# A change to a kernel

A Trainium2 kernel in raw Bass. Each change is traced through the code before it is run; then its result is given, and at the end why.

## The inputs

From the reference program:

~~~python
kernel_name = 'mk_flamingo_gated_d4_seqx_r4_5fc337'
~~~

The reference program's inputs, by name, type and shape:

~~~text
x: float32 [4, 512, 512]
ctx_512: float32 [4, 512, 128]
g_xattn: float32 [4]
g_ffn: float32 [4]
L0_xattn_W_k: float32 [128, 128]
L0_xattn_b_k: float32 [128]
L0_xattn_ln_gamma: float32 [512]
L0_xattn_ln_beta: float32 [512]
L0_ffn_W_syn: float32 [2048, 512]
L0_ffn_b_syn: float32 [2048]
L0_ffn_W_out: float32 [512, 2048]
L0_ffn_b_out: float32 [512]
L0_ffn_gamma: float32 [512]
L0_ffn_beta: float32 [512]
L1_xattn_Wq: float32 [128, 128]
L1_xattn_Wk: float32 [128, 128]
L1_xattn_gamma_raw: float32 []
L1_ffn_weight: float32 [512, 512]
L1_ffn_scale_weight: float32 [512]
L1_ffn_bias: float32 [512]
L2_xattn_Wq: float32 [2048, 512]
L2_xattn_w_kc_q: float32 [16, 128, 384]
L2_xattn_w_kc_kv: float32 [16, 128, 128]
L2_xattn_W_qr: float32 [16, 384, 64]
L2_xattn_W_kr: float32 [16, 128, 64]
L2_xattn_Wo: float32 [512, 2048]
L2_ffn_select_weight: float32 [8, 512, 8]
L2_ffn_select_mean_diff: float32 [8, 512]
L2_ffn_imp_center: float32 [8]
L2_ffn_imp_slope: float32 [8]
L2_ffn_lora_update: float32 [8, 512, 8]
L2_ffn_lora_degen: float32 [8, 512, 8]
L2_ffn_bias_w: float32 [8, 512]
L2_ffn_debias_w: float32 [8, 512]
L3_xattn_Wq: float32 [512, 512]
L3_xattn_Wkv_expand: float32 [1024, 128]
L3_xattn_Wout: float32 [512, 512]
L3_ffn_gate_w: float32 [2, 512]
L3_ffn_w_gate: float32 [2, 2048, 512]
L3_ffn_w_up: float32 [2, 2048, 512]
L3_ffn_w_down: float32 [2, 512, 2048]
~~~

## The kernel

This version passes the check below. Parts that the changes do not touch are left out, as marked.

~~~python
import math
from contextlib import ExitStack
import numpy as np
import concourse.bass as bass
# ... lines 5 to 10 stand in the diff
P = 128
B, S, D, DC = 4, 512, 512, 128
TILES = B * S // P
TB = S // P
C = D // P
HID = 2048
HC = HID // P
A_WORDS = 3 * B * S + 3 * DC + 1 + 11 * S + 32
BANK = 512
LN_EPS = 1e-5
class InOrder:
    def __init__(self, eng, sem):
        self.eng, self.sem, self.base, self.n = eng, sem, 0, 0
# ... lines 24 to 27 left out
    def later(self, instruction):
        self.n += 1
        instruction.then_inc(self.sem, 1)
    def enter(self, i, per):
        outer = (self.base, self.n)
        self.base, self.n = self.base + self.n + i * per, 0
        return outer
    def leave(self, outer, turns, per):
        assert self.n == per, f"{self.sem}: {self.n} steps a turn, not {per}"
        self.base, self.n = outer[0], outer[1] + turns * per
def program(nc, inp, out, stages=8):
    ctx = ExitStack()
    with ctx:
        sems = {}
        def sem(name):
            if name not in sems:
                sems[name] = ctx.enter_context(nc.semaphore(name))
            return sems[name]
# ... lines 46 to 52 stand in the diff
        minus_half = sb("minus_half", [P, TB])
        xn = sb("xn", [P, TB, D])
        xT_hi = sb("xT_hi", [P, C, S], F32R)
        xT_lo = sb("xT_lo", [P, C, S], F32R)
        ln_stats = sb("ln_stats", [P, TB, 6])
        ln_mv = sb("ln_mv", [P, TB, 2])
        ln_var = sb("ln_var", [P, TB])
        ln_rstd = sb("ln_rstd", [P, TB])
        def mm3(pe, o, l_hi, l_lo, r_hi, r_lo, start, stop):
            pe.matmul(o, l_hi, r_hi, start=start, stop=False)
            pe.matmul(o, l_hi, r_lo, start=False, stop=False)
            return pe.matmul(o, l_lo, r_hi, start=False, stop=stop)
        def plain(eng):
            eng.sem_inc(sem("plain"), 1)
        def end_stage(eng, n):
            eng.drain().then_inc(sem("stage_done"), 1)
# ... lines 69 to 75 stand in the diff
            for j in range(TB):
                (k.later if j < TB - 1 else k)(dve.bn_aggr(ln_mv[:, j, :], ln_stats[:, j, :]))
            dve.tensor_scalar(ln_var[:, :], ln_mv[:, :, 1], LN_EPS, None, ALU.add).then_inc(sem("ln_var"), 1)
            dve.wait_ge(sem("ln_rstd"), ln_turn(s, i) + 1)
            for j in range(TB):
                dve.tensor_scalar(xn[:, j, :], X[:, i * TB + j, :], ln_mv[:, j, 0:1], ln_rstd[:, j:j + 1],
                                  ALU.subtract, ALU.mult).then_inc(sem("ln_xn"), 1)
            dve.wait_ge(sem("ln_xn"), TB * (ln_turn(s, i) + 1))
            for j in range(TB):
                dve.wait_ge(sem("ln_xT_hi"), TB * ln_turn(s, i) + j + 1)
                q = slice(j * P, (j + 1) * P)
                dve.tensor_tensor(xT_lo[:, :, q], ps[:, j, :].rearrange("p (c t) -> p c t", c=C),
                                  xT_hi[:, :, q].bitcast(F32), ALU.subtract).then_inc(sem("ln_xT"), 1)
            dve.wait_ge(sem("ln_xT"), TB * (ln_turn(s, i) + 1))
        def norm_pool(pool, s, i):
            pool.wait_ge(sem("ln_var"), ln_turn(s, i) + 1)
            pool.tensor_tensor(ln_rstd[:, :], ln_var[:, :], minus_half[:, :], ALU.pow).then_inc(sem("ln_rstd"), 1)
        def norm_tensor(pe, s, i):
            for j in range(TB):
                pe.wait_ge(sem("ln_xn"), TB * ln_turn(s, i) + j + 1)
                for c in range(C):
                    t = pe.transpose(ps[:, j, c * P:(c + 1) * P], xn[:, j, c * P:(c + 1) * P], ident[:, :])
                t.then_inc(sem("ln_xT_ps"), 1)
            pe.wait_ge(sem("ln_xT"), TB * (ln_turn(s, i) + 1))
        def norm_scalar(act, s, i):
            for j in range(TB):
                act.wait_ge(sem("ln_xT_ps"), TB * ln_turn(s, i) + j + 1)
                act.activation(xT_hi[:, :, j * P:(j + 1) * P], ps[:, j, :].rearrange("p (c t) -> p c t", c=C),
                               ACT.Copy).then_inc(sem("ln_xT_hi"), 1)
# ... lines 105 to 262 left out
        g_diag = m("g_diag", [P, TB, P])
        stack["G"].close()
# ... lines 265 to 285 stand in the diff
            sp.dma_start(tg[:, 0:4], inp["g_xattn"].partition_broadcast(P)).then_inc(sem("tg_in"), 16)
            sp.dma_start(tg[:, 4:8], inp["g_ffn"].partition_broadcast(P)).then_inc(sem("tg_in"), 16)
            for dst, src in ((a_ctxT[:, :], inp["ctxT"]), (a_wk[:, :], inp["l0_wkT"]), (a_bk[:, :], inp["l0_bk"]),
                             (a_gamma[:, :], inp["l0_gamma"].partition_broadcast(P)),
                             (a_beta[:, :], inp["l0_beta"].partition_broadcast(P))):
                sp.dma_start(dst, src).then_inc(sem("a_in"), 16)
# ... lines 292 to 317 left out
                    sp.wait_ge(sem("e_blob_used"), n + 1)
# ... lines 319 to 336 left out
                    sp.wait_ge(sem("e_ctx_used"), i + 1)
# ... lines 338 to 352 left out
            if stages > 6:
                sp.wait_ge(sem("stage_done"), 24)
                for n, src in enumerate(("l3_wqT", "l3_woT", "l3_wkvT")):
                    sp.wait_ge(sem("g_raw_used"), n)
                    dst = g_w[:, :, :] if n < 2 else g_w[:, 0:2, :].rearrange("p a n -> p (a n)")
                    sp.dma_start(dst, inp[src]).then_inc(sem("g_in"), 16)
                with sp.Fori(0, B) as i:
                    sp.wait_ge(sem("g_ctx_used"), i + 1)
# ... lines 361 to 376 stand in the diff
            k(pool.memset(ident[:, :], 0.0))
            k(pool.memset(ones[:, :], 1.0))
            k(pool.memset(minus_half[:, :], -0.5))
            pool.affine_select(out=ident[:, :], in_=ident[:, :], compare_op=ALU.not_equal, fill=1.0, base=0,
                               pattern=[[-1, P]], channel_multiplier=1).then_inc(sem("consts"), 1)
# ... lines 382 to 387 left out
            if stages > 1:
                with pool.Fori(0, B) as i:
# ... lines 390 to 392 left out
                    k.leave(o, B, 1 + SEARCH_POOL_STEPS * ROUNDS)
                    for j in range(TB):
# ... lines 395 to 401 stand in the diff
                        pool.affine_select(out=g_mask[:, :], in_=g_mask[:, :], compare_op=ALU.is_ge, fill=NEG, base=0,
# ... lines 403 to 416 stand in the diff
            act.activation(tg[:, :], tg[:, :], ACT.Tanh).then_inc(sem("tg"), 1)
            act.wait_ge(sem("a_in"), 80)
            act.activation(a_ctx_hi[:, :], a_ctxT[:, :], ACT.Copy).then_inc(sem("weights_hi"), 1)
            act.activation(a_wk_hi[:, :], a_wk[:, :], ACT.Copy).then_inc(sem("weights_hi"), 1)
            with act.Fori(0, B) as i:
# ... lines 422 to 431 left out
                for j in range(TB):
                    act.wait_ge(sem("a_max"), i * TB + j + 1)
                    act.activation(a_sim[:, j % 2, :], a_sim[:, j % 2, :], ACT.Exp, bias=a_st[:, j % 2, 9:10],
                                   accum_out=a_st[:, j % 2, 10:11]).then_inc(sem("a_exp"), 1)
# ... lines 436 to 451 left out
                act.activation(c_ctx_hi[:, :], c_ctxT[:, :], ACT.Copy).then_inc(sem("weights_hi"), 1)
                act.activation(c_w_hi[:, :, :], c_w[:, :, :], ACT.Copy).then_inc(sem("weights_hi"), 1)
# ... lines 454 to 469 left out
                act.activation(d_w_hi[:, :, :], d_w[:, :, :], ACT.Copy).then_inc(sem("weights_hi"), 1)
# ... lines 471 to 528 left out
                act.activation(f_w_hi[:, :, :], f_w[:, :, :], ACT.Copy).then_inc(sem("weights_hi"), 1)
                act.activation(f_d_hi[:, :], f_d[:, :], ACT.Copy).then_inc(sem("weights_hi"), 1)
                with act.Fori(0, B) as i:
                    norm_scalar(act, "f", i)
                    act.wait_ge(sem("ln_xn"), TB * (ln_turn("f", i) + 1))
# ... lines 534 to 541 left out
            if stages > 6:
                for n, dst in enumerate((g_wq_hi, g_wo_hi)):
                    act.wait_ge(sem("g_in"), 16 * (n + 1))
                    act.activation(dst[:, :, :], g_w[:, :, :], ACT.Copy).then_inc(sem("weights_hi"), 1)
                act.wait_ge(sem("g_in"), 48)
                act.activation(g_wkv_hi[:, :], g_w[:, 0:2, :].rearrange("p a n -> p (a n)"), ACT.Copy).then_inc(sem("weights_hi"), 1)
                act.wait_ge(sem("g_mask"), 1)
                act.activation(g_mask_r[:, :], g_mask[:, :], ACT.Copy).then_inc(sem("weights_hi"), 1)
                act.activation(g_ident_r[:, :], ident[:, :], ACT.Copy).then_inc(sem("weights_hi"), 1)
# ... lines 551 to 557 left out
                def g_exp_scalar(h, hh):
                    for t in range(TB):
                        act.wait_ge(sem("score_max"), h * TB + t + 1)
                        act.activation(g_p[:, t, 0:(t + 1) * P], ps[:, t, 0:(t + 1) * P], ACT.Exp, bias=g_st[:, hh % 2, t:t + 1],
                                       accum_out=g_st[:, hh % 2, 4 + t:5 + t]).then_inc(sem("exp"), 1)
# ... lines 563 to 577 left out
                with act.Fori(0, B) as i:
# ... lines 579 to 581 left out
                    for m_ in range(C):
                        act.wait_ge(sem("g_q_ps"), i * C + m_ + 1)
                        act.activation(g_qT[:, m_, :], ps[:, 2 + m_ % 2, :], ACT.Copy, scale=G_SCALE).then_inc(sem("g_q"), 1)
                        act.wait_ge(sem("g_k_ps"), i * C + m_ + 1)
                        act.activation(g_kT[:, m_, :], ps[:, 4 + m_ % 2, :], ACT.Copy).then_inc(sem("g_k"), 1)
# ... lines 587 to 590 left out
                    with act.Fori(0, C - 1) as g:
                        g_heads_scalar(i * C + g, g, False)
# ... lines 593 to 634 stand in the diff
            k = InOrder(dve, sem("dve_steps"))
            dve.wait_ge(sem("consts"), 1)
            dve.wait_ge(sem("tg"), 1)
            dve.wait_ge(sem("weights_hi"), HI_BEFORE["a"] + 2)
            k(dve.tensor_tensor(a_ctx_lo[:, :], a_ctxT[:, :], a_ctx_hi[:, :].bitcast(F32), ALU.subtract))
            dve.tensor_tensor(a_wk_lo[:, :], a_wk[:, :], a_wk_hi[:, :].bitcast(F32), ALU.subtract).then_inc(sem("weights"), 1)
            dve.wait_ge(sem("weights"), READY["a"])
            with dve.Fori(0, B) as i:
                per = 2 * TB + TB * 9
# ... lines 644 to 702 left out
                dve.sem_inc(sem("weights"), 1)
# ... lines 704 to 755 left out
                dve.wait_ge(sem("weights_hi"), HI_BEFORE["c"] + 2)
                k(dve.tensor_tensor(c_ctx_lo[:, :], c_ctxT[:, :], c_ctx_hi[:, :].bitcast(F32), ALU.subtract))
                dve.tensor_tensor(c_w_lo[:, :, :], c_w[:, :, :], c_w_hi[:, :, :].bitcast(F32), ALU.subtract).then_inc(sem("weights"), 1)
# ... lines 759 to 801 left out
                dve.wait_ge(sem("weights_hi"), HI_BEFORE["d"] + 1)
                dve.tensor_tensor(d_w_lo[:, :, :], d_w[:, :, :], d_w_hi[:, :, :].bitcast(F32), ALU.subtract).then_inc(sem("weights"), 1)
# ... lines 804 to 818 left out
                dve.memset(e_zero[:, :].bitcast(F32), 0.0).then_inc(sem("zeros"), 1)
# ... lines 820 to 858 left out
                                              ALU.subtract).then_inc(sem("e_mg"), 1)
                            dve.tensor_tensor(g_[1], ps[:, 2, :], g_[0].bitcast(F32), ALU.subtract).then_inc(sem("e_mg"), 1)
                        dve.wait_ge(sem("e_wkr_hi"), 2 * i + v + 1)
                        dve.wait_ge(sem("e_mg"), 4 * (2 * i + v + 1) + 1)
# ... lines 863 to 865 left out
                        dve.sem_inc(sem("e_blob_used"), 1)
# ... lines 867 to 877 left out
                    dve.sem_inc(sem("e_ctx_used"), 1)
# ... lines 879 to 906 left out
                dve.wait_ge(sem("weights_hi"), HI_BEFORE["f"] + 2)
                k(dve.tensor_tensor(f_w_lo[:, :, :], f_w[:, :, :], f_w_hi[:, :, :].bitcast(F32), ALU.subtract))
                k(dve.tensor_tensor(f_d_lo[:, :], f_d[:, :], f_d_hi[:, :].bitcast(F32), ALU.subtract))
                dve.tensor_tensor(f_q[:, :, :], f_q[:, :, :], f_w[:, :, :], ALU.mult).then_inc(sem("weights"), 1)
# ... lines 911 to 965 left out
            if stages > 6:
                for n, (dst, hi) in enumerate(((g_wq_lo, g_wq_hi), (g_wo_lo, g_wo_hi))):
                    dve.wait_ge(sem("weights_hi"), HI_BEFORE["g"] + n + 1)
                    dve.tensor_tensor(dst[:, :, :], g_w[:, :, :], hi[:, :, :].bitcast(F32), ALU.subtract).then_inc(sem("g_raw_used"), 1)
                dve.wait_ge(sem("weights_hi"), HI_BEFORE["g"] + 5)
                dve.tensor_tensor(g_wkv_lo[:, :], g_w[:, 0:2, :].rearrange("p a n -> p (a n)"), g_wkv_hi[:, :].bitcast(F32), ALU.subtract)\
                    .then_inc(sem("weights"), 1)
# ... lines 973 to 1006 left out
                with dve.Fori(0, B) as i:
                    per = 2 * TB + C * 4
# ... lines 1009 to 1011 left out
                    dve.tensor_tensor(g_ctx_lo[:, :], g_ctxT[:, :], g_ctx_hi[:, :].bitcast(F32), ALU.subtract).then_inc(sem("g_ctx_used"), 1)
# ... lines 1013 to 1018 left out
                    with dve.Fori(0, C - 1) as g:
                        o2 = k.enter(g, 4)
# ... lines 1021 to 1023 left out
                    for j in range(TB):
                        n = i * TB + j
                        dve.wait_ge(sem("y_ps"), 2 * TILES + n + 1)
                        dve.scalar_tensor_tensor(X[:, n, :], ps[:, 2 + j % 2, :], tg[:, 3:4], X[:, n, :], ALU.mult, ALU.add)\
                            .then_inc(sem("y_used"), 1)
                    dve.wait_ge(sem("y_used"), 2 * TILES + TB * (i + 1))
# ... lines 1030 to 1105 stand in the diff
            pe.wait_ge(sem("consts"), 1)
            pe.wait_ge(sem("weights"), READY["a"])
            with pe.Fori(0, B) as i:
                norm_tensor(pe, "a", i)
# ... lines 1110 to 1131 left out
                pe.wait_ge(sem("weights"), READY["b"])
# ... lines 1133 to 1169 left out
                pe.wait_ge(sem("weights"), READY["c"])
# ... lines 1171 to 1192 left out
                pe.wait_ge(sem("weights"), READY["d"])
# ... lines 1194 to 1278 left out
                            pe.wait_ge(sem("e_mg"), 2 * n + 1)
# ... lines 1280 to 1284 left out
                        pe.wait_ge(sem("e_mg"), 4 * (2 * i + v + 1) + 1)
# ... lines 1286 to 1292 left out
                    pe.wait_ge(sem("zeros"), 1)
# ... lines 1294 to 1314 left out
                pe.wait_ge(sem("weights"), READY["f"])
# ... lines 1316 to 1339 left out
            if stages > 6:
                pe.wait_ge(sem("weights"), READY["g"])
# ... lines 1342 to 1376 left out
                with pe.Fori(0, B) as i:
                    norm_tensor(pe, "g", i)
                    pe.wait_ge(sem("g_ctx_used"), i + 2)
# ... lines 1380 to 1399 left out
                    for j in range(TB):
                        if j >= 2:
                            pe.wait_ge(sem("y_used"), 2 * TILES + i * TB + j - 1)
                        q = slice(j * P, (j + 1) * P)
                        for c in range(C):
                            t = mm3(pe, ps[:, 2 + j % 2, :], xT_hi[:, c, q], xT_lo[:, c, q], g_wo_hi[:, c, :], g_wo_lo[:, c, :], c == 0, c == C - 1)
                        t.then_inc(sem("y_ps"), 1)
# ... lines 1407 to 1462 stand in the diff
READY = {stage: n + 1 for n, stage in enumerate("abcdfgh")}
E_HEADS, E_R, E_CQ = 16, 64, 384
E_CUTS = np.cumsum([0, E_CQ, 3 * E_R, D, DC, D]).tolist()
# ... lines 1466 to 1473 left out
F_N, F_K = 136, 72
G_HD = 32
# ... lines 1476 to 1481 stand in the diff
SIM_K = max(1, int(S * 0.3))
SIM1_SCALE = 1.0 / (math.sqrt(32.0) * 4)
def layout(v):
    f = np.ascontiguousarray
    def cut(a):
        return f(a.reshape(a.shape[0] // P, P, a.shape[1]).transpose(1, 0, 2))
    ctx2 = v["ctx_512"].reshape(B * S, DC)
    return {
# ... lines 1490 to 1499 left out
        **rope(),
        "ctx": f(ctx2.reshape(B, TB, P, DC).transpose(0, 2, 1, 3)),
# ... lines 1502 to 1510 stand in the diff
    sin, cos = (np.repeat(t(freqs).astype(np.float32), 2, axis=-1) for t in (np.sin, np.cos))
    sin = np.concatenate([-sin[:, :DC // 2], sin[:, DC // 2:]], 1)
    return {n: np.ascontiguousarray(t.reshape(TB, P, DC).transpose(1, 0, 2)) for n, t in (("cos", cos), ("sin", sin))}
# ... lines 1514 to 1531 left out
def experts(v):
    g, u = (v[n].reshape(2, HC, P, C, P).transpose(0, 1, 4, 3, 2).reshape(2, HC, P, D) for n in ("L3_ffn_w_gate", "L3_ffn_w_up"))
    d = v["L3_ffn_w_down"].transpose(0, 2, 1).reshape(2, HC, P, D)
    return np.ascontiguousarray(np.concatenate([g, u, d], 3)).reshape(2 * HC, P, H_BLOB)
# ... lines 1536 to 1546 left out
~~~

## The check

Each version is built for the chip and then run in the instruction-level simulator with its race detector on. The run must end, and the outputs must be finite and agree with the reference within bounds. A version can fail by a data race, a semaphore race, a deadlock, NaN or inf, wrong values, a read of memory that it has not written, or a refusal by the build. The simulator fills memory that was never written with NaN and refuses most reads of bytes that still belong to an earlier tile.

## Change 1, to the kernel above

~~~diff
--- before.py
+++ after.py
@@ -5,6 +5,7 @@
 from concourse import mybir
 F32 = mybir.dt.float32
 F32R = mybir.dt.float32r
+I32 = mybir.dt.int32
 ALU = mybir.AluOpType
 ACT = mybir.ActivationFunctionType
 AX = mybir.AxisListType
@@ -46,7 +47,8 @@
         def sb(name, shape, dt=F32, where=ctx):
             return where.enter_context(nc.sbuf_tensor(name, shape, dt))
         ps = ctx.enter_context(nc.psum_tensor("ps", [P, 8, BANK], F32))
-        X = sb("X", [P, TILES, D])
+        X_rows = sb("X_rows", [P, TILES, ROW])
+        X = X_rows[:, :, 0:D]
         tg = sb("tg", [P, 8])
         ident = sb("ident", [P, P])
         ones = sb("ones", [P, P])
@@ -69,7 +71,7 @@
             eng.wait_ge(sem("stage_done"), 4 * (n + 1))
         def ln_turn(s, i):
             return B * "abcdefgh".index(s) + i
-        def norm_vector(dve, k, s, i, X=X):
+        def norm_vector(dve, k, s, i):
             for j in range(TB):
                 (k.later if j < TB - 1 else k)(dve.bn_stats(ln_stats[:, j, :], X[:, i * TB + j, :]))
             plain(dve)
@@ -265,21 +267,31 @@
         m = mem("H")
         h_w = m("h_w", [P, 2, H_BLOB])
         h_w_hi, h_w_lo = m("h_w_hi", [P, 2, H_BLOB], F32R), m("h_w_lo", [P, 2, H_BLOB], F32R)
-        h_diag, h_gain = m("h_diag", [P, 2, S]), m("h_gain", [P, 2, S])
-        h_gw = m("h_gw", [P, C, 2])
-        h_gw_hi, h_gw_lo = m("h_gw_hi", [P, C, 2], F32R), m("h_gw_lo", [P, C, 2], F32R)
+        h_gw = m("h_gw", [P, 2, D])
+        h_junk = m("h_junk", [P, D])
+        h_before = m("h_before", [P, P])
+        h_const = m("h_const", [P, 2 * TILES + 2 * B])
+        h_stats, h_mv = m("h_stats", [P, TILES, 6]), m("h_mv", [P, TILES, 2])
+        h_r = m("h_r", [P, 8, TILES])
+        h_cum = m("h_cum", [P, 2, 32])
+        h_pos, h_id = m("h_pos", [P, TILES], I32), m("h_id", [P, TILES], I32)
+        h_slot, h_same = m("h_slot", [P, H_SLOTS + 1]), m("h_same", [P, B])
+        h_pick = m("h_pick", [P, 8])
+        h_go = m("h_go", [P, 8], I32)
+        h_extra = m("h_extra", [P, TB, ROW])
+        h_gain = m("h_gain", [P, 2, TB])
+        h_y = m("h_y", [P, TB, D])
+        h_x2_hi, h_x2_lo = m("h_x2_hi", [P, C, S], F32R), m("h_x2_lo", [P, C, S], F32R)
         h_sg = m("h_sg", [P, 2, S])
         h_h = m("h_h", [P, 2, S])
         h_h_hi, h_h_lo = m("h_h_hi", [P, 2, S], F32R), m("h_h_lo", [P, 2, S], F32R)
-        h_l = m("h_l", [P, 6, TB, 2])
-        h_s = m("h_s", [P, 4, TB])
-        h_zero = m("h_zero", [P, S], F32R)
+        h_xT = [(xT_hi, xT_lo), (h_x2_hi, h_x2_lo)]
+        h_sorted = nc.dram_tensor("h_sorted", (B * S, ROW), F32, kind="Internal").ap()
         stack["H"].close()
         block = ctx.enter_context(nc.Block())
         @block.sync
         def _(sp):
-            for name in ("e_blob_used", "e_blob_used", "e_ctx_used", "e_g_used0", "e_g_used1", "g_ctx_used", "h_gu_used", "h_gu_used", "h_d_used", "h_d_used",
-                         "h_down", "h_down", "h_gu_ps", "h_gu_ps", "h_h", "h_h", "e_mg", "e_pair_kept0", "e_pair_kept1"):
+            for name in ("e_blob_used", "e_blob_used", "e_ctx_used", "e_g_used0", "e_g_used1", "g_ctx_used", "e_mg", "e_pair_kept0", "e_pair_kept1"):
                 sp.sem_inc(sem(name), 1)
             sp.sem_inc(sem("qk_ps"), QK_AHEAD)
             sp.dma_start(X[:, 0:TB, :], inp["x"][:, 0:TB, :]).then_inc(sem("x_in"), 16)
@@ -361,16 +373,32 @@
                     sp.dma_start(g_ctxT[:, :], inp["ctxT"][:, bass.ts(i, S)]).then_inc(sem("g_ctx_in"), 16)
             if stages > 7:
                 sp.wait_ge(sem("stage_done"), 28)
-                sp.dma_start(h_gw[:, :, :], inp["l3_gateT"]).then_inc(sem("h_gw_in"), 16)
-                with sp.Fori(0, B) as i:
-                    with sp.Fori(0, HC) as f:
-                        for u in range(2):
-                            n = i * (2 * HC) + f * 2 + u
-                            sp.wait_ge(sem("h_gu_used"), n + 1)
-                            sp.dma_start(h_w[:, u, 0:2 * D], inp["l3_blob"][f * 2 + u, :, 0:2 * D]).then_inc(sem(f"h_gu_in{u}"), 16)
-                            sp.wait_ge(sem("h_d_used"), n + 1)
-                            sp.dma_start(h_w[:, u, 2 * D:], inp["l3_blob"][f * 2 + u, :, 2 * D:]).then_inc(sem(f"h_d_in{u}"), 16)
-            sp.wait_ge(sem("x_out"), 16 * B)
+                for e in range(2):
+                    sp.dma_start(h_gw[:, e, :], inp["l3_gate"][e].partition_broadcast(P)).then_inc(sem("h_route_in"), 16)
+                sp.dma_start(h_const[:, :], inp["route"]).then_inc(sem("h_route_in"), 16)
+                def h_load(n, chunk):
+                    u = n % 2
+                    if n >= 2:
+                        sp.wait_ge(sem("h_gu_lo"), n - 1)
+                    sp.dma_start(h_w[:, u, 0:2 * D], inp["l3_blob"][chunk, :, 0:2 * D]).then_inc(sem(f"h_gu_in{u}"), 16)
+                    if n >= 2:
+                        sp.wait_ge(sem("h_d_lo"), n - 1)
+                    sp.dma_start(h_w[:, u, 2 * D:], inp["l3_blob"][chunk, :, 2 * D:]).then_inc(sem(f"h_d_in{u}"), 16)
+                h_load(0, HC)
+                h_load(1, HC + 1)
+                blocks = h_sorted.rearrange("(b j p) d -> b p j d", b=B, p=P)
+                sp.wait_ge(sem("h_route"), 5)
+                first = [sp.value_load(h_go[0:1, b:b + 1], min_val=0, max_val=HC) for b in range(B)]
+                mixed = sp.value_load(h_go[0:1, B:B + 1], min_val=0, max_val=B - 1)
+                sp.wait_ge(sem("h_scattered"), 16 * TILES)
+                sp.dma_start(h_extra[:, :, :], blocks[mixed]).then_inc(sem("h_block_in"), 16)
+                for b in range(B):
+                    sp.wait_ge(sem("h_block_in"), 16 * (b + 1))
+                    sp.dma_start(X_rows[:, b * TB:(b + 1) * TB, :], blocks[b]).then_inc(sem("h_block_in"), 16)
+                for n in range(2, H_SLOTS * HC):
+                    s, f = n // HC, n % HC
+                    h_load(n, first[s - 1] + f if s else HC + f)
+            sp.wait_ge(sem("x_out"), 16 * TILES)
         @block.gpsimd
         def _(pool):
             k = InOrder(pool, sem("pool_steps"))
@@ -395,7 +423,7 @@
                         pool.wait_ge(sem("b_y_var"), i * TB + j + 1)
                         pool.tensor_tensor(b_st[:, 8:9], b_st[:, 7:8], minus_half[:, 0:1], ALU.pow).then_inc(sem("b_y_rstd"), 1)
                 end_stage(pool, 1)
-            for n, name in enumerate("cdefgh", 2):
+            for n, name in enumerate("cdefg", 2):
                 if stages > n:
                     if name == "g":
                         k(pool.memset(g_mask[:, :], 0.0))
@@ -403,14 +431,36 @@
                                            pattern=[[-1, P]], channel_multiplier=1).then_inc(sem("g_mask"), 1)
                     with pool.Fori(0, B) as i:
                         norm_pool(pool, name, i)
-                        if name == "h":
-                            pool.wait_ge(sem("h_y_used"), TB * (i + 1))
-                            pool.dma_start(out[:, bass.ts(i, TB), :], X[:, bass.ts(i, TB), :]).then_inc(sem("x_out"), 16)
                         if name == "c":
                             o = k.enter(i, 1 + SEARCH_POOL_STEPS * ROUNDS)
                             search_pool(pool, k, "c", i, *(c_tk[:, r, :] for r in range(6)), SIM_K, S)
                             k.leave(o, B, 1 + SEARCH_POOL_STEPS * ROUNDS)
                     end_stage(pool, n)
+            if stages > 7:
+                k(pool.memset(h_before[:, :], 1.0))
+                pool.affine_select(out=h_before[:, :], in_=h_before[:, :], compare_op=ALU.is_gt, fill=0.0, base=0,
+                                   pattern=[[1, P]], channel_multiplier=-1).then_inc(sem("h_pool"), 1)
+                pool.wait_ge(sem("h_route"), 1)
+                pool.tensor_tensor(h_r[:, 1, :], h_r[:, 0, :], minus_half[:, 0:1].broadcast_to([P, TILES]), ALU.pow).then_inc(sem("h_pool"), 1)
+                pool.wait_ge(sem("h_route"), 4)
+                for n in range(TILES):
+                    pool.indirect_dma_start(h_sorted[:, :], bass.IndirectOffsetOnAxis(h_pos[:, n:n + 1], 0), X_rows[:, n, :], None)\
+                        .then_inc(sem("h_scattered"), 16)
+                rows = out.rearrange("p c d -> (p c) d")
+                for s in range(H_SLOTS):
+                    pool.wait_ge(sem("ln_var"), ln_turn("h", s) + 1)
+                    pool.tensor_tensor(ln_rstd[:, :], ln_var[:, :], minus_half[:, :], ALU.pow).then_inc(sem("ln_rstd"), 1)
+                    if s >= 2:
+                        pool.wait_ge(sem("h_y_used"), TB * s)
+                        for t in range(TB * (s - 2), TB * (s - 1)):
+                            pool.indirect_dma_start(rows, bass.IndirectOffsetOnAxis(h_id[:, t:t + 1], 0), X_rows[:, t, 0:D], None)\
+                                .then_inc(sem("x_out"), 16)
+                for j in range(TB):
+                    pool.wait_ge(sem("h_y_used"), TB * (H_SLOTS - 1) + j + 1)
+                    t = TB * (B - 1) + j
+                    pool.indirect_dma_start(rows, bass.IndirectOffsetOnAxis(h_id[:, t:t + 1], 0), X_rows[:, t, 0:D], None)\
+                        .then_inc(sem("x_out"), 16)
+                end_stage(pool, 7)
         @block.scalar
         def _(act):
             act.wait_ge(sem("tg_in"), 32)
@@ -593,42 +643,44 @@
                     g_heads_scalar(i * C + C - 1, C - 1, True)
                 end_stage(act, 6)
             if stages > 7:
-                act.wait_ge(sem("h_gw_in"), 16)
-                act.activation(h_gw_hi[:, :, :], h_gw[:, :, :], ACT.Copy).then_inc(sem("weights_hi"), 1)
-                def h_gu_scalar(m_, u):
-                    n = 2 * m_ + u
-                    act.wait_ge(sem(f"h_gu_in{u}"), 16 * (m_ + 1))
+                def h_gu_scalar(n):
+                    u = n % 2
+                    act.wait_ge(sem(f"h_gu_in{u}"), 16 * (n // 2 + 1))
+                    if n >= 2:
+                        act.wait_ge(sem("h_gu_ps"), n - 1)
+                    act.activation(h_w_hi[:, u, 0:2 * D], h_w[:, u, 0:2 * D], ACT.Copy).then_inc(sem("h_gu_hi"), 1)
+                def h_d_scalar(n):
+                    u = n % 2
+                    act.wait_ge(sem(f"h_d_in{u}"), 16 * (n // 2 + 1))
+                    if n >= 2:
+                        act.wait_ge(sem("h_down"), n - 1)
+                    act.activation(h_w_hi[:, u, 2 * D:], h_w[:, u, 2 * D:], ACT.Copy).then_inc(sem("h_d_hi"), 1)
+                def h_hidden_scalar(n):
+                    u = n % 2
                     act.wait_ge(sem("h_gu_ps"), n + 1)
-                    act.activation(h_w_hi[:, u, 0:2 * D], h_w[:, u, 0:2 * D], ACT.Copy).then_inc(sem("h_gu_hi"), 1)
-                def h_d_scalar(m_, u):
-                    n = 2 * m_ + u
-                    act.wait_ge(sem(f"h_d_in{u}"), 16 * (m_ + 1))
-                    act.wait_ge(sem("h_down"), n + 1)
-                    act.activation(h_w_hi[:, u, 2 * D:], h_w[:, u, 2 * D:], ACT.Copy).then_inc(sem("h_d_hi"), 1)
-                def h_hidden_scalar(n, u):
-                    act.wait_ge(sem("h_gu_ps"), n + 3)
                     act.activation(h_sg[:, u, :], ps[:, u, :], ACT.Silu).then_inc(sem("h_sg"), 1)
-                    act.wait_ge(sem("h_h"), n + 3)
+                    act.wait_ge(sem("h_h"), n + 1)
                     act.activation(h_h_hi[:, u, :], h_h[:, u, :], ACT.Copy).then_inc(sem("h_h_hi"), 1)
-                with act.Fori(0, B) as i:
-                    h_gu_scalar(i * HC, 0)
-                    h_gu_scalar(i * HC, 1)
-                    h_d_scalar(i * HC, 0)
-                    norm_scalar(act, "h", i)
-                    act.wait_ge(sem("h_logit"), i + 1)
-                    act.activation(h_l[:, 2, :, :], h_l[:, 1, :, :], ACT.Exp).then_inc(sem("h_le"), 1)
-                    with act.Fori(0, HC - 1) as f:
-                        m_ = i * HC + f
-                        h_hidden_scalar(2 * m_, 0)
-                        h_gu_scalar(m_ + 1, 0)
-                        h_d_scalar(m_, 1)
-                        h_hidden_scalar(2 * m_ + 1, 1)
-                        h_gu_scalar(m_ + 1, 1)
-                        h_d_scalar(m_ + 1, 0)
-                    last = (i + 1) * HC - 1
-                    h_hidden_scalar(2 * last, 0)
-                    h_d_scalar(last, 1)
-                    h_hidden_scalar(2 * last + 1, 1)
+                def h_turned_scalar(s, j, bank):
+                    act.wait_ge(sem("ln_xT_ps"), TB * ln_turn("h", s) + j + 1)
+                    act.activation(h_xT[s % 2][0][:, :, j * P:(j + 1) * P], ps[:, bank, :].rearrange("p (c t) -> p c t", c=C), ACT.Copy)\
+                        .then_inc(sem("ln_xT_hi"), 1)
+                act.wait_ge(sem("h_route"), 2)
+                act.activation(h_r[:, 5, :], h_r[:, 4, :], ACT.Exp).then_inc(sem("h_e"), 1)
+                h_gu_scalar(0)
+                h_gu_scalar(1)
+                h_d_scalar(0)
+                for j in range(TB):
+                    h_turned_scalar(0, j, j)
+                for n in range(H_SLOTS * HC):
+                    s, f = n // HC, n % HC
+                    h_hidden_scalar(n)
+                    if H_TURN <= f < H_TURN + TB and s + 1 < H_SLOTS:
+                        h_turned_scalar(s + 1, f - H_TURN, n % 2)
+                    if n + 2 < H_SLOTS * HC:
+                        h_gu_scalar(n + 2)
+                    if n + 1 < H_SLOTS * HC:
+                        h_d_scalar(n + 1)
                 end_stage(act, 7)
         @block.vector
         def _(dve):
@@ -1030,76 +1082,131 @@
                     k.leave(o, B, per)
                 end_stage(dve, 6)
             if stages > 7:
-                dve.wait_ge(sem("weights_hi"), HI_BEFORE["h"] + 1)
-                dve.memset(h_zero[:, :].bitcast(F32), 0.0).then_inc(sem("zeros"), 1)
-                dve.tensor_tensor(h_gw_lo[:, :, :], h_gw[:, :, :], h_gw_hi[:, :, :].bitcast(F32), ALU.subtract).then_inc(sem("weights"), 1)
-                def h_gu_vector(n, u):
+                dve.wait_ge(sem("h_route_in"), 48)
+                h_idx, h_rows = h_const[:, 0:TILES], h_const[:, TILES:2 * TILES]
+                starts, numbers = h_const[:, 2 * TILES:2 * TILES + B], h_const[:, 2 * TILES + B:]
+                var, rstd, raw, d, neg, ex, s1, s0 = (h_r[:, q, :] for q in range(8))
+                k(dve.tensor_tensor(h_gw[:, 0, :], h_gw[:, 1, :], h_gw[:, 0, :], ALU.subtract))
+                k.later(dve.memset(h_cum[:, :, :], 0.0))
+                for n in range(TILES):
+                    k(dve.bn_stats(h_stats[:, n, :], X[:, n, :]))
+                    k(dve.bn_aggr(h_mv[:, n, :], h_stats[:, n, :]))
+                    k.later(dve.scalar_tensor_tensor(h_junk[:, :], X[:, n, :], h_mv[:, n, 0:1], h_gw[:, 0, :], ALU.subtract, ALU.mult,
+                                                     accum_out=raw[:, n:n + 1]))
+                dve.tensor_scalar(var, h_mv[:, :, 1], LN_EPS, None, ALU.add).then_inc(sem("h_route"), 1)
+                dve.wait_ge(sem("h_pool"), 2)
+                dve.wait_ge(k.sem, k.base + k.n)
+                k(dve.tensor_tensor(d, raw, rstd, ALU.mult))
+                dve.scalar_tensor_tensor(neg, d, -1.0, d, ALU.mult, ALU.min).then_inc(sem("h_route"), 1)
+                k(dve.tensor_scalar(s1, d, 0.0, None, ALU.is_gt))
+                k(dve.tensor_scalar(s0, s1, -1.0, 1.0, ALU.mult, ALU.add))
+                k(dve.tensor_copy(h_cum[:, 0, 8:8 + TILES], s0))
+                for q, by in enumerate((1, 2, 4, 8)):
+                    src, dst = h_cum[:, q % 2, :], h_cum[:, 1 - q % 2, :]
+                    t = dve.tensor_tensor(dst[:, 8:8 + TILES], src[:, 8:8 + TILES], src[:, 8 - by:8 - by + TILES], ALU.add)
+                    k(t) if by < 8 else t.then_inc(sem("h_route"), 1)
+                k.later(dve.tensor_tensor(h_idx, h_idx, s1, ALU.mult))
+                k.later(dve.tensor_copy(X_rows[:, :, D + 1], s1))
+                k.later(dve.tensor_copy(X_rows[:, :, D + 2], h_rows))
+                dve.wait_ge(sem("h_e"), 1)
+                k(dve.tensor_scalar(ex, ex, 1.0, None, ALU.add))
+                k(dve.reciprocal(ex, ex))
+                k(dve.tensor_scalar(X_rows[:, :, D], ex, tg[:, 7:8], None, ALU.mult))
+                dve.wait_ge(sem("h_rank_ps"), 1)
+                k.later(dve.tensor_copy(h_pick[:, 0:1], ps[:, 0, TILES:TILES + 1]))
+                dve.tensor_tensor(h_pos[:, :], h_idx, ps[:, 0, 0:TILES], ALU.add).then_inc(sem("h_route"), 1)
+                dve.wait_ge(k.sem, k.base + k.n)
+                n0, mixed = h_pick[:, 0:1], h_pick[:, 1:2]
+                k(dve.tensor_scalar(h_slot[:, 1:1 + B], starts, n0, None, ALU.is_ge))
+                k(dve.tensor_scalar(h_pick[:, 4:4 + B - 1], starts[:, 1:B], n0, None, ALU.is_le))
+                k(dve.tensor_reduce(mixed, h_pick[:, 4:4 + B - 1], AX.X, ALU.add))
+                k(dve.tensor_scalar(h_same[:, :], numbers, mixed, None, ALU.is_equal))
+                k(dve.tensor_tensor(h_pick[:, 4:4 + B], h_same[:, :], h_slot[:, 1:1 + B], ALU.mult))
+                k(dve.tensor_reduce(h_pick[:, 2:3], h_pick[:, 4:4 + B], AX.X, ALU.add))
+                k(dve.tensor_scalar(h_slot[:, 0:1], h_pick[:, 2:3], 1.0, None, ALU.add))
+                k(dve.tensor_scalar(h_go[:, 0:B], h_slot[:, 1:1 + B], float(HC), None, ALU.mult))
+                dve.tensor_copy(h_go[:, B:B + 1], mixed).then_inc(sem("h_route"), 1)
+                def h_gu_vector(n):
+                    u = n % 2
                     dve.wait_ge(sem("h_gu_hi"), n + 1)
                     dve.tensor_tensor(h_w_lo[:, u, 0:2 * D], h_w[:, u, 0:2 * D], h_w_hi[:, u, 0:2 * D].bitcast(F32), ALU.subtract)\
-                        .then_inc(sem("h_gu_used"), 1)
-                def h_d_vector(n, u):
+                        .then_inc(sem("h_gu_lo"), 1)
+                def h_d_vector(n):
+                    u = n % 2
                     dve.wait_ge(sem("h_d_hi"), n + 1)
                     dve.tensor_tensor(h_w_lo[:, u, 2 * D:], h_w[:, u, 2 * D:], h_w_hi[:, u, 2 * D:].bitcast(F32), ALU.subtract)\
-                        .then_inc(sem("h_d_used"), 1)
-                def h_hidden_vector(n, u, e):
+                        .then_inc(sem("h_d_lo"), 1)
+                def h_hidden_vector(n):
+                    u = n % 2
                     dve.wait_ge(sem("h_sg"), n + 1)
-                    k(dve.tensor_tensor(h_sg[:, u, :], ps[:, 2 + u, :], h_sg[:, u, :], ALU.mult))
-                    dve.tensor_tensor(h_h[:, u, :], h_sg[:, u, :], h_gain[:, e, :], ALU.mult).then_inc(sem("h_h"), 1)
+                    dve.tensor_tensor(h_h[:, u, :], ps[:, 2 + u, :], h_sg[:, u, :], ALU.mult).then_inc(sem("h_h"), 1)
                     dve.wait_ge(sem("h_h_hi"), n + 1)
                     dve.tensor_tensor(h_h_lo[:, u, :], h_h[:, u, :], h_h_hi[:, u, :].bitcast(F32), ALU.subtract).then_inc(sem("h_h_lo"), 1)
-                with dve.Fori(0, B) as i:
-                    per = 2 * TB + 9 + 2 * TB - 1 + 2 * HC
-                    o = k.enter(i, per)
-                    first = i * 2 * HC
-                    h_gu_vector(first, 0)
-                    h_gu_vector(first + 1, 1)
-                    h_d_vector(first, 0)
-                    norm_vector(dve, k, "h", i)
-                    dve.wait_ge(sem("h_l_ps"), i + 1)
-                    k(dve.tensor_copy(h_l[:, 0, :, :], ps[:, 0, 0:2 * TB].rearrange("p (t e) -> p t e", t=TB)))
-                    k(dve.tensor_reduce(h_s[:, 0, :], h_l[:, 0, :, :], AX.X, ALU.max))
-                    dve.tensor_tensor(h_l[:, 1, :, :], h_l[:, 0, :, :], h_s[:, 0, :].unsqueeze(2).broadcast_to([P, TB, 2]), ALU.subtract)\
-                        .then_inc(sem("h_logit"), 1)
-                    dve.wait_ge(sem("h_le"), i + 1)
-                    ee = h_l[:, 2, :, :]
-                    k(dve.tensor_reduce(h_s[:, 1, :], ee, AX.X, ALU.add))
-                    k(dve.reciprocal(h_s[:, 1, :], h_s[:, 1, :]))
-                    k(dve.tensor_tensor(h_l[:, 3, :, :], ee, h_s[:, 1, :].unsqueeze(2).broadcast_to([P, TB, 2]), ALU.mult))
-                    p0, p1 = h_l[:, 3, :, 0], h_l[:, 3, :, 1]
-                    k(dve.tensor_tensor(h_l[:, 4, :, 1], p1, p0, ALU.is_gt))
-                    k(dve.tensor_scalar(h_l[:, 4, :, 0], h_l[:, 4, :, 1], -1.0, 1.0, ALU.mult, ALU.add))
-                    k(dve.tensor_tensor(h_l[:, 5, :, :], h_l[:, 4, :, :], h_l[:, 3, :, :], ALU.mult))
-                    k(dve.tensor_scalar(h_l[:, 5, :, :], h_l[:, 5, :, :], tg[:, 7:8], None, ALU.mult))
-                    for n in range(2 * TB):
-                        e, j = n // TB, n % TB
-                        t = dve.tensor_scalar(h_diag[:, e, j * P:(j + 1) * P], ident[:, :], h_l[:, 5, j, e:e + 1], None, ALU.mult)
-                        k(t) if n < 2 * TB - 1 else t.then_inc(sem("h_diag"), 1)
-                    dve.wait_ge(sem("h_gain_ps"), i + 1)
-                    dve.tensor_copy(h_gain[:, :, :], ps[:, 2:4, :]).then_inc(sem("h_gain"), 1)
-                    dve.wait_ge(sem("h_gain"), i + 1)
-                    for e in range(2):
-                        turns = HC // 2 - e
-                        plain(dve)
-                        with dve.Fori(0, turns) as f:
-                            o2 = k.enter(f, 2)
-                            n = first + e * HC + 2 * f
-                            h_hidden_vector(n, 0, e)
-                            h_gu_vector(n + 2, 0)
-                            h_d_vector(n + 1, 1)
-                            h_hidden_vector(n + 1, 1, e)
-                            h_gu_vector(n + 3, 1)
-                            h_d_vector(n + 2, 0)
-                        k.leave(o2, turns, 2)
-                    last = first + 2 * HC - 2
-                    h_hidden_vector(last, 0, 1)
-                    h_d_vector(last + 1, 1)
-                    h_hidden_vector(last + 1, 1, 1)
-                    dve.wait_ge(sem("h_y_ps"), i + 1)
-                    for j in range(TB):
-                        n = i * TB + j
-                        dve.tensor_tensor(X[:, n, :], ps[:, 4 + j, :], X[:, n, :], ALU.add).then_inc(sem("h_y_used"), 1)
-                    dve.wait_ge(sem("h_y_used"), TB * (i + 1))
-                    k.leave(o, B, per)
+                def h_x(s):
+                    return X_rows[:, (s - 1) * TB:s * TB, :] if s else h_extra[:, :, :]
+                def h_stats_vector(s, j):
+                    if j == 0:
+                        dve.wait_ge(sem("h_block_in"), 16 * (s + 1))
+                    k(dve.bn_stats(ln_stats[:, j, :], h_x(s)[:, j, 0:D]))
+                    k(dve.bn_aggr(ln_mv[:, j, :], ln_stats[:, j, :]))
+                def h_var_vector(s):
+                    dve.tensor_scalar(ln_var[:, :], ln_mv[:, :, 1], LN_EPS, None, ALU.add).then_inc(sem("ln_var"), 1)
+                    k(dve.tensor_scalar(h_gain[:, s % 2, :], h_x(s)[:, :, D + 1], h_slot[:, s:s + 1], None, ALU.is_equal))
+                    k(dve.tensor_tensor(h_gain[:, s % 2, :], h_gain[:, s % 2, :], h_x(s)[:, :, D], ALU.mult))
+                    if s:
+                        k(dve.tensor_copy(h_id[:, (s - 1) * TB:s * TB], h_x(s)[:, :, D + 2]))
+                def h_xn_vector(s, j):
+                    if j == 0:
+                        dve.wait_ge(sem("ln_rstd"), ln_turn("h", s) + 1)
+                    dve.tensor_scalar(xn[:, j, :], h_x(s)[:, j, 0:D], ln_mv[:, j, 0:1], ln_rstd[:, j:j + 1],
+                                      ALU.subtract, ALU.mult).then_inc(sem("ln_xn"), 1)
+                def h_turned_vector(s, j, bank):
+                    hi, lo = (x[:, :, j * P:(j + 1) * P] for x in h_xT[s % 2])
+                    dve.wait_ge(sem("ln_xT_hi"), TB * ln_turn("h", s) + j + 1)
+                    dve.tensor_tensor(lo, ps[:, bank, :].rearrange("p (c t) -> p c t", c=C), hi.bitcast(F32), ALU.subtract).then_inc(sem("ln_xT"), 1)
+                def h_extra_vector(s, j):
+                    k(dve.scalar_tensor_tensor(h_x(s)[:, j, 0:D], h_y[:, j, :], h_same[:, s - 1:s], h_x(s)[:, j, 0:D], ALU.mult, ALU.add))
+                def h_out_vector(s):
+                    dve.wait_ge(sem("h_y_ps"), s + 1)
+                    for j in range(TB):
+                        if s:
+                            dve.scalar_tensor_tensor(h_x(s)[:, j, 0:D], ps[:, 4 + j, :], h_gain[:, s % 2, j:j + 1], h_x(s)[:, j, 0:D], ALU.mult, ALU.add)\
+                                .then_inc(sem("h_y_used"), 1)
+                        else:
+                            dve.tensor_scalar(h_y[:, j, :], ps[:, 4 + j, :], h_gain[:, 0, j:j + 1], None, ALU.mult).then_inc(sem("h_y_used"), 1)
+                    dve.wait_ge(sem("h_y_used"), TB * (s + 1))
+                h_gu_vector(0)
+                h_gu_vector(1)
+                h_d_vector(0)
+                for j in range(TB):
+                    h_stats_vector(0, j)
+                h_var_vector(0)
+                for j in range(TB):
+                    h_xn_vector(0, j)
+                for j in range(TB):
+                    h_turned_vector(0, j, j)
+                for n in range(H_SLOTS * HC):
+                    s, f = n // HC, n % HC
+                    h_hidden_vector(n)
+                    if f == 0 and s:
+                        h_out_vector(s - 1)
+                    if s + 1 < H_SLOTS and H_TURN <= f < H_TURN + TB:
+                        h_turned_vector(s + 1, f - H_TURN, n % 2)
+                    if n + 2 < H_SLOTS * HC:
+                        h_gu_vector(n + 2)
+                    if n + 1 < H_SLOTS * HC:
+                        h_d_vector(n + 1)
+                    if s + 1 < H_SLOTS:
+                        if f < TB:
+                            h_stats_vector(s + 1, f)
+                        if f == TB:
+                            h_var_vector(s + 1)
+                        if f in (TB + 1, TB + 2):
+                            for j in range(2):
+                                h_xn_vector(s + 1, 2 * (f - TB - 1) + j)
+                    if s and H_TURN + TB <= f < H_TURN + 2 * TB:
+                        h_extra_vector(s, f - H_TURN - TB)
+                h_out_vector(H_SLOTS - 1)
                 end_stage(dve, 7)
         @block.tensor
         def _(pe):
@@ -1407,56 +1514,56 @@
                     pe.wait_ge(sem("y_used"), 2 * TILES + TB * (i + 1))
                 end_stage(pe, 6)
             if stages > 7:
-                pe.wait_ge(sem("weights"), READY["h"])
-                pe.wait_ge(sem("zeros"), 2)
-                def h_gate_up(n, u):
-                    pe.wait_ge(sem("h_gu_used"), n + 3)
-                    pe.wait_ge(sem("h_h"), n + 1)
+                pe.wait_ge(sem("h_pool"), 1)
+                pe.wait_ge(sem("h_route"), 3)
+                pe.matmul(ps[:, 0, 0:TILES + 2], ones[:, :], h_cum[:, 0, 7:7 + TILES + 2], start=True, stop=False)
+                pe.matmul(ps[:, 0, 0:TILES], h_before[:, :], h_r[:, 7, :], start=False, stop=True).then_inc(sem("h_rank_ps"), 1)
+                def h_turned_tensor(s, j, bank):
+                    pe.wait_ge(sem("ln_xn"), TB * ln_turn("h", s) + j + 1)
+                    for c in range(C):
+                        t = pe.transpose(ps[:, bank, c * P:(c + 1) * P], xn[:, j, c * P:(c + 1) * P], ident[:, :])
+                    t.then_inc(sem("ln_xT_ps"), 1)
+                def h_gate_up(n):
+                    s, f, u = n // HC, n % HC, n % 2
+                    if f == 0:
+                        pe.wait_ge(sem("ln_xT"), TB * ln_turn("h", s + 1))
+                    if s + 1 < H_SLOTS and H_TURN + 2 <= f < H_TURN + 2 + TB:
+                        pe.wait_ge(sem("ln_xT"), TB * ln_turn("h", s + 1) + f - H_TURN - 1)
+                    pe.wait_ge(sem("h_gu_lo"), n + 1)
+                    if n >= 2:
+                        pe.wait_ge(sem("h_h"), n - 1)
+                    hi, lo = h_xT[s % 2]
                     for w in range(2):
                         for c in range(C):
                             q = slice(w * D + c * P, w * D + (c + 1) * P)
-                            t = mm3(pe, ps[:, 2 * w + u, :], h_w_hi[:, u, q], h_w_lo[:, u, q], xT_hi[:, c, :], xT_lo[:, c, :], c == 0, c == C - 1)
+                            t = mm3(pe, ps[:, 2 * w + u, :], h_w_hi[:, u, q], h_w_lo[:, u, q], hi[:, c, :], lo[:, c, :], c == 0, c == C - 1)
                     t.then_inc(sem("h_gu_ps"), 1)
-                def h_down(n, u):
-                    pe.wait_ge(sem("h_d_used"), n + 3)
+                def h_down(n):
+                    s, f, u = n // HC, n % HC, n % 2
+                    pe.wait_ge(sem("h_d_lo"), n + 1)
                     pe.wait_ge(sem("h_h_lo"), n + 1)
+                    if f == 0 and s:
+                        pe.wait_ge(sem("h_y_used"), TB * s)
                     for j in range(TB):
                         q = slice(j * P, (j + 1) * P)
-                        for a, b in ((h_h_hi, h_w_hi), (h_h_hi, h_w_lo), (h_h_lo, h_w_hi)):
-                            t = pe.matmul(ps[:, 4 + j, :], a[:, u, q], b[:, u, 2 * D:], start=False, stop=False, skip_group_check=True)
+                        t = mm3(pe, ps[:, 4 + j, :], h_h_hi[:, u, q], h_h_lo[:, u, q], h_w_hi[:, u, 2 * D:], h_w_lo[:, u, 2 * D:], f == 0, f == HC - 1)
                     t.then_inc(sem("h_down"), 1)
-                with pe.Fori(0, B) as i:
-                    norm_tensor(pe, "h", i)
-                    for j in range(TB):
-                        q = slice(j * P, (j + 1) * P)
-                        for c in range(C):
-                            t = mm3(pe, ps[:, 0, 2 * j:2 * j + 2], xT_hi[:, c, q], xT_lo[:, c, q], h_gw_hi[:, c, :], h_gw_lo[:, c, :], c == 0, c == C - 1)
-                    t.then_inc(sem("h_l_ps"), 1)
-                    pe.wait_ge(sem("h_logit"), i + 1)
-                    for j in range(TB):
-                        pe.matmul(ps[:, 4 + j, :], h_zero[:, 0:P], h_zero[:, :], start=True, stop=False, skip_group_check=True)
-                    pe.wait_ge(sem("h_diag"), i + 1)
-                    for e in range(2):
-                        t = pe.matmul(ps[:, 2 + e, :], ones[:, :], h_diag[:, e, :], start=True, stop=True)
-                    t.then_inc(sem("h_gain_ps"), 1)
-                    pe.wait_ge(sem("h_gain"), i + 1)
-                    first = i * 2 * HC
-                    h_gate_up(first, 0)
-                    plain(pe)
-                    with pe.Fori(0, HC - 1) as f:
-                        n = first + 2 * f
-                        h_gate_up(n + 1, 1)
-                        h_down(n, 0)
-                        h_gate_up(n + 2, 0)
-                        h_down(n + 1, 1)
-                    last = first + 2 * HC - 2
-                    h_gate_up(last + 1, 1)
-                    h_down(last, 0)
-                    h_down(last + 1, 1)
-                    for j in range(TB):
-                        t = pe.matmul(ps[:, 4 + j, :], h_zero[:, 0:P], h_zero[:, :], start=False, stop=True, skip_group_check=True)
-                    t.then_inc(sem("h_y_ps"), 1)
-                    pe.wait_ge(sem("h_y_used"), TB * (i + 1))
+                    if f == HC - 1:
+                        pe.wait_ge(sem("h_down"), n + 1)
+                        pe.sem_inc(sem("h_y_ps"), 1)
+                for j in range(TB):
+                    if j == 0:
+                        pe.wait_ge(sem("h_route"), 4)
+                    h_turned_tensor(0, j, j)
+                h_gate_up(0)
+                for n in range(H_SLOTS * HC):
+                    s, f = n // HC, n % HC
+                    if n + 1 < H_SLOTS * HC:
+                        h_gate_up(n + 1)
+                    if s + 1 < H_SLOTS and H_TURN <= f < H_TURN + TB:
+                        pe.wait_ge(sem("h_sg"), n + 1)
+                        h_turned_tensor(s + 1, f - H_TURN, n % 2)
+                    h_down(n)
                 end_stage(pe, 7)
 NEG = -1.0e30
 HI_BEFORE = {"a": 0, "c": 2, "d": 4, "f": 5, "g": 7, "h": 12}
@@ -1476,6 +1583,8 @@
 G_HEADS_BEFORE = B * E_HEADS
 G_SCALE = float(1.0 / np.sqrt(np.float32(32)))
 H_BLOB = 3 * D
+ROW = D + 4
+H_SLOTS, H_TURN = B + 1, 7
 SYN_K = max(1, int(HID * (1.0 - 0.9)))
 ROUNDS = 26
 SEARCH_STEPS, SEARCH_POOL_STEPS = 6, 5
@@ -1502,9 +1611,13 @@
         "l2_heads": heads(v), "l2_wkr": f(v["L2_xattn_W_kr"].reshape(8, 2, DC, E_R).transpose(0, 2, 1, 3).reshape(8, DC, P)),
         **select_ffn(v, cut),
         "l3_wqT": cut(v["L3_xattn_Wq"].T), "l3_woT": cut(v["L3_xattn_Wout"].T), "l3_wkvT": f(v["L3_xattn_Wkv_expand"].T),
-        "l3_gateT": cut(v["L3_ffn_gate_w"].T), "l3_blob": experts(v),
+        "l3_gate": f(v["L3_ffn_gate_w"]), "route": route(), "l3_blob": experts(v),
         "l1_wT": cut(v["L1_ffn_weight"].T), "l1_scale": f(v["L1_ffn_scale_weight"]), "l1_bias": f(v["L1_ffn_bias"]),
     }
+def route():
+    t, c = np.meshgrid(np.arange(P), np.arange(TILES), indexing="ij")
+    blocks = np.arange(B)[None, :].repeat(P, 0)
+    return np.concatenate([B * S - 1 - (c * P + t), t * TILES + c, blocks * S, blocks], 1).astype(np.float32)
 def rope():
     inv = (1.0 / np.float32(10000.0) ** (np.arange(0, DC, 2, dtype=np.float32) / np.float32(DC))).astype(np.float32)
     freqs = np.arange(S, dtype=np.float32)[:, None] * inv[None, :]
~~~

### Trace

1. The diff in order.
- `I32`, and `X_rows [P,16,ROW]` with `X = X_rows[:, :, 0:D]`; `ROW = D + 4` = 516.
- `norm_vector` loses its `X` argument.
- H buffers: routing tables, `h_extra`, `h_y`, a second xT pair, DRAM `h_sorted`. Pre-increments of the h semaphores go.
- SP: route loads, `h_load`, `value_load`, block reload, `x_out` at 256.
- Pool: h leaves the Fori; `h_before`, rstd, 16 scatters, slot rstd, output scatters.
- Act, DVE, PE: 5 slots of 16 chunks, unrolled; banks 0-3 gate/up, 4-7 down.
- Constants `H_SLOTS` = 5, `H_TURN` = 7; `route()` and `l3_gate`.

2. Space. X_rows takes 33,024 bytes. H is about 36,864 (weights) + 16,384 (x2) + 8,256 + 8,192 + 16,384 (hidden) + 8,000 small, near 94 KB. With about 59 KB common, this is well below 208 KB. Growth for other stages is 256 bytes of X_rows.

3. Are the ranks right? `h_cum` passes go 0→1→0→1→0, so the result is in buffer 0, where PE reads columns 7:25. Column 7 is zero, column 23 is each partition's own total, which the ones matmul sums to n0, and column 24 was memset. The first matmul (`start=True`) writes columns 0-17 and the second (`start=False`) adds the strict lower rank on 0-15, onto set bits. Expert-0 rows get their rank. Expert-1 rows get 2047 − token + n0_before = 2047 − s1_before. The positions are a permutation of 0..2047.

4. Slot experts. With n0=600, starts 0,512,1024,1536 give flags 0,0,1,1 and mixed = 1. The extra slot uses chunks HC+f (expert 1), and `h_slot[0]` = 0+1 selects the expert-1 rows. With n0=512, mixed = 1 has flag 1, so `h_slot[0]` = 2 matches no row and gain is 0. With n0=2048, mixed = 3 and no row matches. `first` is 0 or 16 and mixed is 0..3, both inside the `value_load` bounds.

5. Does the routing chain stall? `h_route` 1 frees Pool, 2 frees Act, 3 with `h_pool` 1 frees PE, 4 frees the scatter and the first transposes, 5 frees SP. DVE waits `h_pool` 2, `h_e` 1, `h_rank_ps` 1, each produced from an earlier step. It reaches 5 without any chunk.

6. Bank 0 after the rank. `k.later(dve.tensor_copy(h_pick...))` reads column 16 and is not waited for before the `h_pos` instruction raises `h_route` to 4. PE then transposes into bank 0 only after `ln_xn`; DVE ran `dve.wait_ge(k.sem, k.base + k.n)` before producing any `xn`. That wait closes the read.

7. Weight slots. Chunk 2 loads into slot 0 after `h_gu_lo` ≥ 1; Act waits `h_gu_in0` ≥ 32 and `h_gu_ps` ≥ 1, so the hi copy of chunk 0 is finished with. Down: `h_d_in0` ≥ 32, `h_down` ≥ 1. Chunk 79: `h_gu_lo` ≥ 78, input 16·40. Each slot semaphore has one DMA in flight, so intermediate counts cannot mislead.

8. Transposes into gate banks. At n=7, PE runs gate_up(8) into banks 0 and 2, waits `h_sg` ≥ 8, then transposes j=0 into bank 1. gate_up(9) writes bank 1 and waits `ln_xT` ≥ 4·turn + 9−7−1 = +1, the j=0 read. At f=12 it waits +4. gate_up(16) waits all four. Slot 0 puts j in banks 0-3 and gate_up(0) waits `ln_xT` for turn 1, the end of slot 0.

9. Hidden buffers. Act overwrites `h_h_hi` for n after `h_d_scalar(n)` waited `h_down` ≥ n−1, which is chunk n−2. PE overwrites gate bank u after `h_h` ≥ n−1, which follows Silu and the product. Down for 16 starts after `h_y_used` ≥ 4; DVE's h_out(0) waits `h_y_ps` 1, raised by PE after `h_down` ≥ 16, before it needs `h_y_used`. No cycle appears.

10. LN scratch. Could `ln_rstd` for s+1 overwrite what xn(s) reads? DVE's turned step for s waited `ln_xT_hi`, which follows PE's wait on every `ln_xn`; the next `ln_var` comes after. `xn` is rewritten at f=5,6, after the previous turn's transposes. Stats of slot s+1 are taken before its block is altered at f=11..14.

11. Output. Pool at s=2,3,4 issues tiles 0-3, 4-7, 8-11 after `h_y_used` 8, 12, 16, and the tail issues 12-15 after 17..20. Total 16 tiles, matching 256. `h_id` = t·16+c is the row in "(p c) d". Each block's ids are written one slot before its results. SP reloads X only after `h_scattered` ≥ 256, so every scatter has landed.

12. Who writes each column of `X_rows` before the scatter? Columns 0..511 come from X. DVE writes `X_rows[:, :, D]`, `[:, :, D + 1]`, `[:, :, D + 2]`, that is 512, 513, 514. Column 515 = D+3 belongs to the tensor because `ROW = D + 4`. `X_rows` is a new name, so every use of it is in the diff, and none writes 515 beforehand. Unchanged code knows only `X`, whose slice stops at 511.

13. Is column 515 read? `pool.indirect_dma_start(h_sorted[:, :], ..., X_rows[:, n, :], None)` takes all 516 columns. At n=0, 128 rows carry the unwritten word to `h_sorted`. The block loads bring it back into `h_extra` and `X_rows`. The only writer of column 515 is the reload, fed by that same scatter.

14. Does it reach a result? Arithmetic uses `0:D`, D, D+1 and D+2; the output takes `0:D`. The values of `out` would therefore be right. The read itself is still of SBUF words that nothing wrote, filled with NaN, on every schedule. The check lists such a read as a failure, though whether the simulator applies it to pure DMA padding is not shown.

15. Weighing. The semaphore, bank and routing steps close by count. The one unclosed place is the first scatter with its fourth padding column, certain on every schedule and met before any expert chunk's matmul. The forecast is a read of never-written memory; the residual chance of passing is that a DMA carrying dead NaN padding is tolerated.

Verdict before the run: it reads memory that it has not written, or goes out of bounds (chance of passing: 40 in 100).

### Result

The version read memory that it had not written, or went out of bounds.

~~~text
RuntimeError: Attempt to read data for sbuf tensor X_rows (id: 6) accessed memory that's partially uninitialized
~~~

## Trying a fix

Steps 12 and 13 found it: `X_rows` in the message is the source of the first scatter, which takes 516 columns while column 515 is unwritten. A memset of `D + 3` beside that of `h_cum` supplies it, keeps `ROW`, and completes before `h_route` reaches 4.

~~~diff
--- before.py
+++ after.py
@@ -1089,4 +1089,5 @@
                 k(dve.tensor_tensor(h_gw[:, 0, :], h_gw[:, 1, :], h_gw[:, 0, :], ALU.subtract))
                 k.later(dve.memset(h_cum[:, :, :], 0.0))
+                k.later(dve.memset(X_rows[:, :, D + 3], 0.0))
                 for n in range(TILES):
                     k(dve.bn_stats(h_stats[:, n, :], X[:, n, :]))
~~~

All 516 columns are now written when the scatter starts. The added step raises only the running `dve_steps` count, which later waits follow, and it takes no space. The scatters, runtime-indexed loads and the whole expert pipeline have not yet run past this point, so a second fault in them could now show; their counts close on paper. Chance of passing: 82 in 100.

The patched version passed the check.

The pass confirms that the unwritten column was the only obstacle the check met, and the scatters and all five slots behind it now run clean under the race detector; the patched version was not run on a chip. The patch cures the fault by a true initialisation: the scatter now carries zeros there. Its order before `h_route` 4 needs no left-out line, since `dve.wait_ge(k.sem, k.base + k.n)` after `h_pool` 2 covers it. It gives up only one small write; `ROW` and every overlap of the change stay.

## Why change 1 failed

The deciding rule comes from the stated check: a DMA's read of SBUF that nothing wrote fails, even where the DMA only carries the word along. Before the change `X` was a tensor of its own with `D` columns, so it had no word beyond those that the input loads fill. By the code, a chip would not be harmed by this: arithmetic uses columns 0 to D + 2 and the output takes `0:D`, so only the checker objects (not run on a chip).

The trace in hindsight. The forecast of a failure was right, and steps 12 and 13 decided it. Recounted: `X_rows` is 16·516·4 = 33,024 bytes; chunk 79 waits for `h_gu_lo` 78 and input 640; the f = 12 wait adds 4; outputs come to 16 tiles, 256. Step 14's doubt, whether the simulator applies the check to a word carried only by DMA, is settled: it does. Step 12 infers the left-out lines from `X_rows` being a new name, which holds. The first run stopped at this read and showed nothing about the later slots in steps 7 to 11; the patched version ran through them and passed.

To carry over. When a change widens a row by side columns and then moves whole rows by DMA, list the writer of every added column before the first full-row read, including a column that no arithmetic uses.
